# A change to a kernel

A Trainium2 kernel in raw Bass. Each change is traced through the code before it is run; then its result is given, and at the end why.

## The inputs

From the reference program:

~~~python
kernel_name = 'mk_xattn_seq_d2_seqx_r4_15ef7e'
~~~

The reference program's inputs, by name, type and shape:

~~~text
x: float32 [2, 512, 512]
ctx_2048: float32 [2, 1024, 512]
mask_Bx1xSxS2_ff0: float32 [2, 1, 512, 1024]
L0_xattn_Wq: float32 [512, 512]
L0_xattn_bq: float32 [512]
L0_xattn_Wk: float32 [512, 128]
L0_xattn_bk: float32 [128]
L0_xattn_Wv: float32 [512, 128]
L0_xattn_bv: float32 [128]
L0_xattn_Wo: float32 [512, 512]
L0_xattn_bo: float32 [512]
L0_xattn_gamma: float32 [512]
L0_xattn_beta: float32 [512]
L1_xattn_ln1_scale: float32 [512]
L1_xattn_ln1_offset: float32 [512]
L1_xattn_wq1: float32 [512, 2048]
L1_xattn_bq1: float32 [2048]
L1_xattn_wk1: float32 [512, 2048]
L1_xattn_bk1: float32 [2048]
L1_xattn_wv1: float32 [512, 2048]
L1_xattn_bv1: float32 [2048]
L1_xattn_wo1: float32 [2048, 512]
L1_xattn_bo1: float32 [512]
L1_xattn_bias_k1: float32 [1, 1, 16, 128]
L1_xattn_bias_v1: float32 [1, 1, 16, 128]
L1_xattn_ln2_scale: float32 [512]
L1_xattn_ln2_offset: float32 [512]
L1_xattn_wq2: float32 [512, 2048]
L1_xattn_bq2: float32 [2048]
L1_xattn_wk2: float32 [512, 2048]
L1_xattn_bk2: float32 [2048]
L1_xattn_wv2: float32 [512, 2048]
L1_xattn_bv2: float32 [2048]
L1_xattn_wo2: float32 [2048, 512]
L1_xattn_bo2: float32 [512]
L1_xattn_bias_k2: float32 [1, 1, 16, 128]
L1_xattn_bias_v2: float32 [1, 1, 16, 128]
L1_xattn_ln_mlp_scale: float32 [512]
L1_xattn_ln_mlp_offset: float32 [512]
L1_xattn_w_fc1: float32 [512, 2048]
L1_xattn_b_fc1: float32 [2048]
L1_xattn_w_fc2: float32 [2048, 512]
L1_xattn_b_fc2: float32 [512]
~~~

## The kernel

This version passes the check below. Parts that the changes do not touch are left out, as marked.

~~~python
from contextlib import ExitStack
import numpy as np
import concourse.bass as bass
from concourse import mybir
F32 = mybir.dt.float32
F32R = mybir.dt.float32r
BF16 = mybir.dt.bfloat16
F16 = mybir.dt.float16
ALU = mybir.AluOpType
ACT = mybir.ActivationFunctionType
AX = mybir.AxisListType
P = 128
B, L, S, D = 2, 512, 1024, 512
CT, LT, ST = D // P, L // P, S // P
KVH, GROUPS, HD = 8, 4, 16
NH0 = KVH * GROUPS
LAYERS, HEADS, KD = 2, 16, 128
PAIRS = HEADS // 2
F = 2048
FPAIRS = F // 256
SCALE0 = HD ** -0.5
SCALE1 = KD ** -0.5
EPS0, EPS1 = 1e-6, 1e-5
# ... lines 24 to 26 left out
KVP = KVH // 2
UNIT = 2 * GROUPS
UNITS0 = KVP * LT
# ... lines 30 to 36 stand in the diff
S_Q0, S_Q1, S_V2, S_V3, S_T, M_START = 0, 1, 2, 7, (3, 5, 8, 10), 12
V2, V3, PV0, Q0, K0, OUT0 = 0, 1, 2, 3, (4, 5), (6, 7, 8, 9)
Q1, K1, PV1, OUT1, V, M_PAIR = 10, (11, 13), 12, (14, 15, 16, 17), (18, 19), 20
L_V2, L_V3, L_PV0, L_T0, L_T1, L_OUT0, L_T2, L_T3 = 0, 1, 2, 3, 5, (7, 8, 9, 10), 11, 13
L_K0, L_PV1, L_OUT1, L_K1, L_V, M_LAST = (15, 17), 16, (18, 19, 20, 21), (22, 23), (24, 25), 26
E_V2, E_V3, E_PV0, E_T0, E_T1, E_OUT0, E_T2, E_T3 = 0, 1, 2, 3, 5, (7, 8, 9, 14), 10, 12
E_PV1, E_OUT1, M_END = 15, (16, 17, 18, 19), 20
M_S = [M_START0, M_START0 + M_START - 2 + PAIRS * M_PAIR - M_PAIR + M_LAST]
M_LOOP = [m + M_START - 2 for m in M_S]
M_TAIL = [m + (PAIRS - 1) * M_PAIR for m in M_LOOP]
M_B = M_TAIL[-1] + M_END
RING1 = 4
F_Q0, F_K0, F_Q1, F_K1 = 0, (1, 2), 3, (4, 5)
FS_K0, FS_K1, FS_Q0, FS_Q1 = (0, 1), (2, 3), 4, 5
F_PAIR, V_PAIR = 6, 4
X_LAYER = HEADS - 2
QK_B = 1 + LAYERS * PAIRS + FPAIRS // 2
V_B = LAYERS * PAIRS
VO_B = 2 * LAYERS * PAIRS + FPAIRS
ROWS = 2 + LAYERS
TURNS = 1 + LAYERS
TURN_ORDER = (2, 3, 0, 1)
PASSES = ((0, 0), (0, 1), (1, 0))
def build(nc, d):
    with ExitStack() as ctx:
        sems = {}
        def sem(name):
            sems[name] = ctx.enter_context(nc.semaphore(name))
            return sems[name]
        start = (nc.sbuf_base + 31) // 32 * 32
        at = [start]
        def sb(name, shape, dt, n=1):
            size = int(np.prod(shape[1:])) * (2 if dt in (BF16, F16) else 4)
            made = []
            for i in range(n):
                made.append(nc.alloc_sbuf_tensor_at(name if n == 1 else f"{name}{i}", shape, dt, offset=at[0]))
                at[0] += (size + 31) // 32 * 32
            return made[0] if n == 1 else made
        ctxT = sb("ctxT", [P, CT, S], F32R, 2)
# ... lines 76 to 81 stand in the diff
        stg_vo = sb("stg_vo", [P, 2, D], F32)
        bv_row = sb("bv_row", [P, 256], F32)
        ident = sb("ident", [P, P], F32)
# ... lines 85 to 88 left out
        cols0q = sb("cols0q", [P, 4], F32)
# ... lines 90 to 95 left out
        region = at[0]
        q_stack = sb("q_stack", [STACK, NH0, L], BF16)
        k_stack = sb("k_stack", [STACK, KVH, S], BF16)
        v32 = sb("v32", [P, ST, KVH, 2 * HD], F32)
        mask = sb("mask", [P, LT, S], F32)
        loop0 = at[0]
        sm = sb("sm", [P, S], F32, 2)
        p0 = sb("p0", [P, S], F32, 2)
        pt0 = sb("pt0", [P, ST, P], F32, RING)
        small_at = at[0]
        nm0 = sb("nm0", [P, 2], F32)
        z0 = sb("z0", [P, 2, UNIT], F32)
# ... lines 108 to 113 stand in the diff
        at[0] = loop0
# ... lines 115 to 130 stand in the diff
        wo = sb("wo", [P, 2, D], F32R, 2)
        proj = sb("proj", [P, 512], F32, 2)
        cT = [nc.alloc_sbuf_tensor_at(f"cT{i}", [P, L], F32R, offset=at[0] - (2 - i) * 2048) for i in range(2)]
        projected_at = at[0]
        kT = [sb(f"kT{h}_", [P, S], F32R, 2) for h in range(2)]
        qT = [sb(f"qT{h}_", [P, L], F32R, 2) for h in range(2)]
        v = sb("v", [P, ST, 256], F32R, 2)
        p = sb("p", [P, S], F32, 2)
        turned_at = at[0]
        pT = sb("pT", [P, 4, ST * P], F32R, 2)
        pb = sb("pb", [P, 4, ST * P], F32)
        gb = nc.alloc_sbuf_tensor_at("gb", [P, 2, D], F32, offset=at[0] - 4 * ST * P * 4)
        row1 = sb("row1", [P, D], F32)
# ... lines 144 to 149 left out
        ends.append(at[0])
        at[0] = turned_at
        h_tok = sb("h_tok", [P, LT, D], F32)
        h_fea = sb("h_fea", [P, CT, L], F32)
        at[0] = projected_at
        g = sb("g", [P, L], F32, 2)
        gT = [[sb(f"gT{k}{i}_", [P, L], F32R, 2) for i in range(2)] for k in range(2)]
        at[0] = max(at[0], loop0)
        wo_even = sb("wo_even", [P, 2, D], F32R, 2)
        assert at[0] <= turned_at
        w2 = (wo_even, wo)
        assert max(ends) <= nc.sbuf_usable_end, (max(ends), nc.sbuf_usable_end)
# ... lines 162 to 166 left out
        scr_bv = nc.dram_tensor("scr_bv", [LAYERS * PAIRS, 256], F32, kind="Internal").ap()
# ... lines 168 to 170 left out
        mask_in, row_in, rows0_in = sem("mask_in"), sem("row_in"), sem("rows0_in")
        qk_in, vo_in, bv_in = sem("qk_in"), sem("vo_in"), sem("bv_in")
        scr_out, stack_in, stack_rest = sem("scr_out"), sem("stack_in"), sem("stack_rest")
        out_done = sem("out_done")
        const_made, zero_made = sem("const_made"), sem("zero_made")
        in_hi = sem("in_hi")
# ... lines 177 to 183 stand in the diff
        m_filled, m_free = sem("m_filled"), sem("m_free")
        part_done = sem("part_done")
# ... lines 186 to 192 left out
        row_added = sem("row_added")
        var_done, sqrt_done, ln_done = sem("var_done"), sem("sqrt_done"), sem("ln_done")
# ... lines 195 to 216 left out
        def k_half(h, i):
            return [x[:, i * 512:(i + 1) * 512] for x in kT[h]]
# ... lines 219 to 232 left out
        def _(sp):
            def apart():
                sp.sem_inc(apart_sp, 1)
            def load_row(k, i):
                sp.wait_ge(row_added, k + 1)
                sp.dma_start(row[:], d["rows"][i, :].partition_broadcast(P)).then_inc(row_in, 16)
# ... lines 239 to 243 left out
            def load_qk(use, src):
                sp.wait_ge(qk_lo, 2 * use + 2)
                sp.dma_start(stg_qk[:], src).then_inc(qk_in, 16)
# ... lines 247 to 249 left out
            def load_bv(k, f):
                sp.wait_ge(proj_lo, 2 + V_PAIR * k)
                sp.dma_start(bv_row[:], scr_bv[f, :].partition_broadcast(P)).then_inc(bv_in, 16)
# ... lines 253 to 264 left out
            def batch(b, last):
# ... lines 266 to 275 left out
                for i in range(6):
                    sp.wait_ge(part_done, b * 6 + i + 1)
                    scr = scr_k[i, :, :, :] if i < 2 else scr_q[i - 2, :, :, :]
                    sp.dma_start(scr, parts[i % 2][:]).then_inc(scr_out, 16)
                    if i == 0:
                        continue
                    sp.wait_ge(scr_out, 16 * (b * 6 + i + 1))
# ... lines 283 to 286 left out
                    if i == 2:
                        sp.dma_start(x_res[:], d["x"][b, :, :, :]).then_inc(xres_in, 16)
# ... lines 289 to 311 left out
                sp.wait_ge(pv0_done, (b + 1) * (STEPS0 // GROUPS))
                sp.dma_start(gb[:], d["rows0"].partition_broadcast(P)).then_inc(rows0_in, 16)
                load_wqk(1)
                for y in range(LAYERS):
                    f0 = y * PAIRS
# ... lines 317 to 334 left out
                for fp in range(1, FPAIRS):
# ... lines 336 to 338 left out
                    if fp == FPAIRS - 3 and not last:
                        sp.wait_ge(h_lo, CT * (b + 1) * TURNS)
# ... lines 341 to 345 left out
                for lt in range(LT):
                    sp.wait_ge(out_ready, b * LT + lt + 1)
                    sp.dma_start(d["out"][b, :, lt, :], x_res[:, lt, :]).then_inc(out_done, 16)
                sp.wait_ge(out_done, 16 * LT * (b + 1))
                apart()
            for j in range(4):
                sp.sem_inc(moved_in[j], 16)
# ... lines 353 to 360 left out
            sp.dma_start(scr_bv, bvr[:, 0, :]).then_inc(bv_out, 16)
# ... lines 362 to 367 left out
        def _(pool):
# ... lines 369 to 375 left out
            pool.sem_inc(proj_lo, 2)
            pool.sem_inc(qk_lo, 2)
            pool.sem_inc(vo_lo, 1)
            pool.sem_inc(moved_lo, 4)
            pool.sem_inc(row_added, 1)
            def lo(out, x, hi):
                return nc.gpsimd.tensor_tensor(out, x, f32(hi), ALU.subtract)
            def lo_qk(use, slot):
                pool.wait_ge(qk_hi, 2 * use + slot + 1)
                flat = [w[:, slot].rearrange("p c n -> p (c n)") for w in wa]
                lo(flat[1], stg_qk[:, slot, :], flat[0]).then_inc(qk_lo, 1)
            def lo_v(use):
                pool.wait_ge(vo_hi, use + 1)
                flat = wa[1][:, 2].rearrange("p c n -> p (c n)"), wa[0][:, 2].rearrange("p c n -> p (c n)")
                lo(flat[0], stg_vo[:].rearrange("p s n -> p (s n)"), flat[1]).then_inc(vo_lo, 1)
            def lo_o(use, w=wo):
                pool.wait_ge(vo_hi, use + 1)
# ... lines 393 to 400 stand in the diff
            def lo_turn(k):
                for i in range(2):
                    pool.wait_ge(h_hi, CT * k + i + 1)
                    c = TURN_ORDER[i]
                    lo(hT[1][:, c, :], h_fea[:, c, :], hT[0][:, c, :]).then_inc(h_lo, 1)
                pool.wait_ge(h_lo, CT * (k + 1))
            with pool.Fori(0, B) as b:
                pool.wait_ge(in_hi, b * (CT + 2) + 1)
                lo(w0kv[1][:], st_kv[:], w0kv[0][:]).then_inc(kv_lo, 1)
                for c in range(CT - 1):
                    pool.wait_ge(in_hi, b * (CT + 2) + 1 + c + 1)
                    lo(ctxT[1][:, c, :], st_ctx[:, c, :], ctxT[0][:, c, :]).then_inc(ctx_lo, 1)
                lo_w0(b * QK_B, w0q)
                pool.wait_ge(xres_in, 16 * (b + 1))
                pool.wait_ge(row_in, 16 * (2 * b + 1))
                add_row()
                def value_rows(f):
                    y, pr = divmod(f, PAIRS)
                    w, at_bias = wob[f % 2], (4 * y + 3) * HEADS + 2 * pr
                    pool.wait_ge(wob_in[f % 2], 16 * (b * PAIRS + f // 2 + 1))
                    nc.gpsimd.tensor_tensor(w[:], w[:], cols[:, at_bias:at_bias + 2].unsqueeze(2)
                                            .to_broadcast([P, 2, D]), ALU.mult).then_inc(wob_scaled, 1)
                    pool.wait_ge(wob_scaled, b * V_B + f + 1)
                    for s in range(2):
                        nc.gpsimd.tensor_tensor(acc[:, y, :], acc[:, y, :], w[:, s, :], ALU.add).then_inc(acc_done, 1)
# ... lines 426 to 429 left out
                for u in range(UNITS0):
# ... lines 431 to 434 left out
                    nc.gpsimd.tensor_tensor(r0[u % 2][:], rz0[:, u % 2, :].unsqueeze(2).to_broadcast([P, UNIT, HD]),
                                            zero[:].unsqueeze(2).to_broadcast([P, UNIT, HD]), ALU.add)\
                        .then_inc(r0_done, 1)
                for y in range(LAYERS):
                    def lo_proj(k):
                        pool.wait_ge(proj_hi, V0 + k + 1)
                        dst = v_tiles(k)
                        lo(dst[1], proj[k % 2][:].rearrange("p (s n) -> p s n", s=2), dst[0]).then_inc(proj_lo, 1)
                    def lo_moved(x, js):
                        for j in js:
                            pool.wait_ge(moved_hi, 4 * x + j + 1)
                            lo(pT[1][:, j, :], f32(pT[1][:, j, :]), pT[0][:, j, :]).then_inc(moved_lo, 1)
                    def denominators(it, h):
                        hs = slice(h * LT, (h + 1) * LT)
                        pool.wait_ge(px_done, 2 * it + h + 1)
                        nc.gpsimd.tensor_tensor(z[:, hs], sums[:, hs], pext[:, hs], ALU.add).then_inc(z_done, 1)
                    f0 = y * PAIRS
                    x0, h0 = (b * LAYERS + y) * X_LAYER, (b * LAYERS + y) * HEADS
                    V0 = (b * V_B + f0) * V_PAIR
                    if y == 0:
# ... lines 455 to 469 stand in the diff
                        if not first:
                            lo_moved(x - 1, (3,))
                        denominators(b * V_B + f, 0)
                        return f, x
                    def body(pr, first):
                        nonlocal V0
                        f, x = pair(pr, first)
                        if not first:
                            V0 = (b * V_B + f) * V_PAIR
                            lo_proj(2)
                            lo_proj(3)
                        for slot in range(2):
                            lo_qk(b * QK_B + 2 + f, slot)
# ... lines 483 to 487 left out
                        V0 = (b * V_B + f + 1) * V_PAIR
                        lo_proj(0)
                        lo_moved(x + 1, (2,))
                        lo_proj(1)
                    body(0, True)
                    with pool.Fori(1, PAIRS - 1) as pr:
                        body(pr, False)
                    f, x = pair(PAIRS - 1, False)
                    V0 = (b * V_B + f) * V_PAIR
                    for i in range(2):
                        lo_qk(b * QK_B + 2 + f, i)
                        lo_proj(2 + i)
                    lo_o(b * VO_B + 2 * f + 1)
                    denominators(b * V_B + f, 1)
# ... lines 502 to 510 stand in the diff
                    if fp % 2 == 1:
                        lo_qk(b * QK_B + 2 + V_B + fp // 2, 0)
# ... lines 513 to 518 stand in the diff
                return nc.scalar.activation(out, in_, ACT.Copy)
            def split_w0(use, w):
                act.wait_ge(qk_in, 16 * (use + 1))
                copy(w[0][:].rearrange("p (s c) n -> p s (c n)", s=2), stg_qk[:]).then_inc(qk_hi, 2)
            def split_qk(use, slot):
                act.wait_ge(qk_in, 16 * (use + 1))
                copy(wa[0][:, slot].rearrange("p c n -> p (c n)"), stg_qk[:, slot, :]).then_inc(qk_hi, 1)
# ... lines 526 to 535 left out
            def turn_hi(k):
                for i, c in enumerate(TURN_ORDER):
                    act.wait_ge(h_done, CT * k + i + 1)
                    copy(hT[0][:, c, :], h_fea[:, c, :]).then_inc(h_hi, 1)
            with act.Fori(0, B) as b:
# ... lines 541 to 550 left out
                act.wait_ge(x_lo, 2 * (b + 1))
# ... lines 552 to 554 left out
                def wide(i, n, col, scale):
                    act.wait_ge(bank_filled, nb + n + 1)
                    act.wait_ge(bank_free, nb + n + 2)
                    if i >= 2:
                        act.wait_ge(part_done, b * 6 + i - 1)
                        act.wait_ge(scr_out, 16 * (b * 6 + max(i - 1, 2)))
                    nc.scalar.activation(tmp0[i % 2][:], ps_m[n % 2][:], ACT.Identity, bias=col, scale=scale)
                    nc.scalar.activation(parts[i % 2][:, 0, :], ps_m[n % 2][:], ACT.Identity, bias=col,
                                         scale=scale).then_inc(bank_free, 1)
                    act.wait_ge(bank_free, nb + n + 3)
                    act.sem_inc(wide_done, 1)
                nb = b * U_B
                for i in range(2):
                    wide(i, i, cols0[:, 4:5], 1.0)
                wide(2, P_Q[0], cols0q[:, 0:1], SCALE0)
                for i in range(1, 3):
                    wide(2 + i, P_Q[i], cols0q[:, i:i + 1], SCALE0)
                t0 = b * STEPS0
                def exp0(t):
# ... lines 574 to 579 left out
                    col = (i % GROUPS) * 2 + i // GROUPS
                    nc.scalar.activation(p0[t % 2][:], sm[t % 2][:], ACT.Exp, bias=nm0[:, t % 2:t % 2 + 1],
                                         scale=-1.0, accum_out=z0[:, u % 2, col:col + 1]).then_inc(exp0_done, 1)
                def copied0(t, q):
                    if t >= RING:
                        act.wait_ge(pv0_done, b * (STEPS0 // GROUPS) + t // GROUPS - 1)
                    act.wait_ge(t0_filled[q], t0 + t + 1)
                    copy(pt0[t % RING][:, 4 * q:4 * q + 4, :], ps_t[q][:].rearrange("p (s n) -> p s n", s=4))\
# ... lines 588 to 600 stand in the diff
                        copy(rb0[u % 2][:], ps_m[u % 2][:, P:2 * P]).then_inc(rb0_done, 1)
                act.wait_ge(rb0_filled, b * UNITS0 + UNITS0)
                copy(rb0[1][:], ps_m[1][:, P:2 * P]).then_inc(rb0_done, 1)
                act.wait_ge(row_added, b * ROWS + 2)
# ... lines 605 to 607 left out
                for y in range(LAYERS):
                    def hi_proj(n, k):
                        act.wait_ge(m_free, rt + n + RING1 + 1)
                        copy(v_tiles(k)[0], proj[k % 2][:].rearrange("p (s n) -> p s n", s=2)).then_inc(proj_hi, 1)
                    def hi_column(n, kind, h, dst):
                        act.wait_ge(m_filled, rt + n + 1)
                        act.sem_inc(apart_act, 1)
# ... lines 615 to 624 left out
                    def turned(n, t):
                        for q in range(2):
                            act.wait_ge(m_filled, rt + n + q + 1)
                            copy(turned_in(pT[0], q, t % LT), turned_from(bank1(n + q))).then_inc(t_hi, 1)
                    def hi_moved(x, js):
                        for j in js:
                            act.wait_ge(moved_in[j], 64 * (x + 1) + 16)
                            copy(pT[0][:, j, :], f32(pT[1][:, j, :])).then_inc(moved_hi, 1)
                    def extra_weights(h):
                        hs = slice(h * LT, (h + 1) * LT)
                        nc.scalar.activation(pext[:, hs], nm[:, hs], ACT.Exp).then_inc(px_done, 1)
                    def hi_c(n):
                        act.wait_ge(proj_lo, V0 + V_PAIR + 2)
                        act.wait_ge(m_filled, rt + n + 1)
                        copy(cT[0][:], bank1(n)[:]).then_inc(c_hi, 1)
                    f0 = y * PAIRS
                    x0, h0 = (b * LAYERS + y) * X_LAYER, (b * LAYERS + y) * HEADS
                    T = (b * V_B + f0) * STEPS
                    V0 = (b * V_B + f0) * V_PAIR
                    rt = b * M_B
                    at_cols = y * 4 * HEADS
                    s0 = M_S[y]
                    if y == 0:
                        split_qk(b * QK_B + 1, 0)
                        split_qk(b * QK_B + 1, 1)
                        split_v(b * VO_B)
                        root(b * ROWS)
                        for i in range(2):
                            hi_column(M_K0[i], 1, 0, k_half(0, i))
# ... lines 654 to 684 stand in the diff
                        it = b * V_B + f
                        T, V0 = it * STEPS, it * V_PAIR
# ... lines 687 to 689 left out
                        if not first:
                            hi_moved(x - 1, (3,))
                            exp_moved(4, x)
                            hi_proj(n + V2, 2)
                            exp_moved(5, x)
                            hi_proj(n + V3, 3)
# ... lines 696 to 703 stand in the diff
                        if not first:
                            hi_c(n + PV0)
                        hi_column(n + Q0, 0, 0, q_all(0))
# ... lines 707 to 715 stand in the diff
                        exp_moved(10, x + 1)
                        hi_c(n + PV1)
                        exp_moved(11, x + 1)
                        extra_weights(0)
                        hi_column(n + K1[1], 1, 1, k_half(1, 1))
                        hi_moved(x + 1, (0, 1))
                        hi_proj(n + V[0], 0)
                        hi_moved(x + 1, (2,))
                        hi_proj(n + V[1], 1)
                    body(0, True)
                    with act.Fori(1, PAIRS - 1) as pr:
                        body(pr, False)
                    f, x = f0 + PAIRS - 1, x0 + X_LAYER
                    it = b * V_B + f
                    T, V0, rt = it * STEPS, it * V_PAIR, b * M_B
                    n = M_TAIL[y]
                    more = y + 1 < LAYERS
                    at_cols = (y + 1) * 4 * HEADS
                    hi_moved(x - 1, (3,))
                    exp_moved(4, x)
                    split_qk(b * QK_B + 2 + f, 0)
                    hi_proj(n + L_V2, 2)
# ... lines 738 to 781 left out
        def _(pe):
# ... lines 783 to 803 left out
            def turn(k, src, ready=None):
                for lt in range(LT):
                    if ready is not None:
                        pe.wait_ge(ln_done, ready + lt + 1)
# ... lines 808 to 812 left out
            def apart():
                pe.sem_inc(apart_pe, 1)
            pe.wait_ge(const_made, 2)
            pe.sem_inc(mlp_out, 2)
            with pe.Fori(0, B) as b:
# ... lines 818 to 829 left out
                for c in range(CT):
                    if c < CT - 1:
                        pe.wait_ge(ctx_lo, b * (CT - 1) + c + 1)
                    else:
                        pe.wait_ge(x_lo, 2 * b + 1)
# ... lines 835 to 838 left out
                def project_q0(i):
                    free(nb + P_Q[i])
                    passes(ps_m[P_Q[i] % 2][:], lambda x, c: w0q[x][:, c, i * P:(i + 1) * P],
                           lambda y, c: hT[y][:, c, :], CT).then_inc(bank_filled, 1)
                def project_v0(i):
                    free(nb + P_V[i])
                    for s in range(2):
                        st = 2 * i + s
                        mm = passes(ps_m[P_V[i] % 2][:, s * 256:(s + 1) * 256],
# ... lines 848 to 861 stand in the diff
                pe.wait_ge(v32_done, b * 5 + 5)
                apart()
                t0, u0, g0 = b * STEPS0, b * UNITS0, b * (STEPS0 // GROUPS)
                def place(t):
                    kp, lt = divmod(t // UNIT, LT)
                    return 2 * kp + t % UNIT // GROUPS, lt, t % GROUPS
                def scores0(t):
# ... lines 869 to 871 left out
                    for n in range(2):
                        mm = nc.tensor.matmul(ps_s[t % 2][:, n * 512:(n + 1) * 512],
                                              q_stack[:, kv * GROUPS + gr, lt * P:(lt + 1) * P],
# ... lines 875 to 887 left out
                def values0(t, i):
# ... lines 889 to 892 left out
                    if i == 0:
                        for q in range(2):
                            pe.wait_ge(t0_copied[q], t0 + t + GROUPS)
# ... lines 896 to 934 left out
                for y in range(LAYERS):
# ... lines 936 to 964 left out
                    def turned(n, t):
                        pe.wait_ge(exp_done, T + t + 1)
                        for q in range(2):
                            free1(n + q)
                            for s in range(4):
                                st = 4 * q + s
                                mm = nc.tensor.transpose(bank1(n + q)[:, s * P:(s + 1) * P],
                                                         p[t % 2][:, st * P:(st + 1) * P], ident[:])
                            mm.then_inc(m_filled, 1)
# ... lines 974 to 994 left out
                    f0 = y * PAIRS
                    it = b * V_B + f0
                    x0, h0 = (b * LAYERS + y) * X_LAYER, (b * LAYERS + y) * HEADS
                    T, V0, rt = it * STEPS, it * V_PAIR, b * M_B
                    s0 = M_S[y]
                    if y == 0:
                        pe.wait_ge(qk_lo, 2 * (b * QK_B + 1) + 4)
# ... lines 1002 to 1033 left out
                    def body(pr, first):
                        nonlocal T, V0, rt
                        f, x = f0 + pr, x0 + 2 * pr
                        it = b * V_B + f
# ... lines 1038 to 1052 left out
                        pe.wait_ge(qk_lo, 2 * (b * QK_B + 2 + f) + 3)
                        project_q(n + Q0, 0)
                        pe.wait_ge(qk_lo, 2 * (b * QK_B + 2 + f) + 4)
# ... lines 1056 to 1076 left out
                    it = b * V_B + f
# ... lines 1078 to 1097 left out
                    if more:
                        pe.wait_ge(qk_lo, 2 * (b * QK_B + 2 + f) + 4)
# ... lines 1100 to 1115 left out
                def hidden(fp):
                    slot = fp % 2
                    pe.wait_ge(qk_lo, 2 * (b * QK_B + 1 + V_B + fp // 2) + slot + 3)
# ... lines 1119 to 1143 left out
        def _(dve):
# ... lines 1145 to 1149 left out
            def apart():
                dve.sem_inc(apart_dve, 1)
            sub = ALU.subtract
            dve.sem_inc(bank_free, 2)
            dve.sem_inc(m_free, RING1)
            dve.sem_inc(pb_done, 2)
            dve.sem_inc(g_lo, 2)
            dve.sem_inc(batch_done, 1)
            dve.wait_ge(const_in, 16 * 6)
            nc.vector.tensor_scalar(cols0q[:], cols0[:, 0:4], SCALE0, None, ALU.mult).then_inc(cols_scaled, 1)
# ... lines 1160 to 1162 left out
            nc.vector.tensor_tensor(bvr[:, 0, :], bvr[:, 0, :], bvr[:, 1, :], sub).then_inc(bv_made, 1)
            dve.wait_ge(col_done, LAYERS)
            def summed(add, free, n):
                for lt in range(LT + 1):
                    if lt < LT:
                        add(lt)
                    if lt > 0:
                        dve.wait_ge(free, n + lt)
                        apart()
# ... lines 1172 to 1183 stand in the diff
                link(nc.vector.tensor_tensor(lnv[:, 3, :], lnv[:, 2, :], lnv[:, 1, :], ALU.add))
                link(nc.vector.reciprocal(lnv[:, 4, :], lnv[:, 3, :]))
            def normal(out, lt):
                return nc.vector.tensor_scalar(out[:, lt, :], x_res[:, lt, :], mean_var[:, lt, 0:1],
                                               lnv[:, 4, lt:lt + 1], sub, ALU.mult)
            def tokens_normal():
                for lt in range(LT):
                    normal(h_tok, lt).then_inc(ln_done, 1)
            def features(k, col):
# ... lines 1193 to 1196 left out
                for i, c in enumerate(TURN_ORDER):
                    dve.wait_ge(turn_filled, CT * k + i + 1)
                    nc.vector.tensor_scalar(h_fea[:, c, :], turned_bank(c), column(0, c), column(1, c),
                                            ALU.mult, ALU.add).then_inc(h_done, 1)
# ... lines 1201 to 1204 left out
            with dve.Fori(0, B) as b:
# ... lines 1206 to 1208 left out
                nc.vector.tensor_tensor(ctxT[1][:, CT - 1, :], st_ctx[:, CT - 1, :], f32(ctxT[0][:, CT - 1, :]), sub)\
                    .then_inc(x_lo, 1)
                dve.wait_ge(in_hi, (b + 1) * (CT + 2))
                nc.vector.tensor_tensor(hT[1][:], st_x[:], f32(hT[0][:]), sub).then_inc(x_lo, 1)
                def three_parts(i):
                    dve.wait_ge(wide_done, b * 6 + i + 1)
                    apart()
                    t, u, part = tmp0[i % 2][:], tmp_lo[:], parts[i % 2]
                    link(nc.vector.tensor_tensor(u, t, part[:, 0, :], sub))
# ... lines 1218 to 1230 stand in the diff
                        of = v32[:, 2 * i:2 * i + 2, :, :].rearrange("p s (k e) d -> p s k e d", e=2)[:, :, :, e, :]
                        nc.vector.tensor_tensor(
                            of[:, :, :, e * HD:(e + 1) * HD],
                            bank.rearrange("p s (k e d) -> p s k e d", e=2, d=HD)[:, :, :, e, :],
                            bv0[:].rearrange("p (k e d) -> p k e d", e=2, d=HD)[:, :, e, :].unsqueeze(1)
# ... lines 1236 to 1243 stand in the diff
                def maxima0(t):
                    lt, i = t // UNIT % LT, t % 2
# ... lines 1246 to 1248 left out
                    apart()
                    nc.vector.tensor_tensor_reduce(sm[i][:], ps_s[i][:], mask[:, lt, :], -1.0, 3.0e38,
                                                   ALU.add, ALU.min, nm0[:, i:i + 1]).then_inc(max0_done, 1)
                def copied0(t, q):
                    if t >= RING:
                        dve.wait_ge(pv0_done, b * (STEPS0 // GROUPS) + t // GROUPS - 1)
                    dve.wait_ge(t0_filled[q], t0 + t + 1)
                    nc.vector.tensor_copy(pt0[t % RING][:, 4 * q:4 * q + 4, :],
# ... lines 1257 to 1262 left out
                def normalised(u):
                    kp, lt = divmod(u, LT)
                    dve.wait_ge(rb0_done, u0 + u + 1)
                    nc.vector.tensor_tensor(aT0[:, kp, lt * P:(lt + 1) * P], ps_m[u % 2][:, 0:P], rb0[u % 2][:],
# ... lines 1267 to 1280 stand in the diff
                        normalised(t // UNIT - 1)
                normalised(UNITS0 - 1)
                n0 = nb + U_PROJ0
                dve.wait_ge(row_added, b * ROWS + 2)
                def add_out(lt):
                    dve.wait_ge(bank_filled, n0 + lt + 1)
                    nc.vector.tensor_tensor(x_res[:, lt, :], ps_m[lt % 2][:], x_res[:, lt, :], ALU.add)\
                        .then_inc(bank_free, 1)
                summed(add_out, bank_free, n0 + 2)
                for y in range(LAYERS):
                    def column(kind, h):
                        return cols[:, bass.ds(at_cols + kind * HEADS + h, 1)]
                    def lo_column(n, k, kind, h, dst):
                        dve.wait_ge(col_hi, F0 + k + 1)
                        nc.vector.scalar_tensor_tensor(out=dst[1], in0=bank1(n)[:], scalar=column(kind, h),
                                                       in1=f32(dst[0]), op0=ALU.add, op1=sub).then_inc(m_free, 1)
                    def add_bv(n, k):
                        dve.wait_ge(m_filled, rt + n + 1)
                        dve.wait_ge(proj_lo, V0 + k + 1)
                        nc.vector.tensor_tensor(proj[k % 2][:].rearrange("p (s n) -> p s n", s=2),
                                                bank1(n)[:].rearrange("p (s n) -> p s n", s=2),
                                                bv_row[:].unsqueeze(1).to_broadcast([P, 2, 256]), ALU.add)\
                            .then_inc(m_free, 1)
                    def maxima(t):
                        i = t % STEPS
                        dve.wait_ge(s_filled, T + t + 1)
                        nc.vector.tensor_reduce(nmx[:, i:i + 1], ps_s[t % 2][:], AX.X, ALU.max, negate=True)\
                            .then_inc(raw_done, 1)
                        dve.wait_ge(raw_done, T + t + 1)
                        nc.vector.tensor_scalar(nm[:, i:i + 1], nmx[:, i:i + 1], 0.0, SCALE1,
                                                ALU.min, ALU.mult).then_inc(nm_done, 1)
                    def turned(n, t, k):
                        for q in range(2):
                            dve.wait_ge(t_hi, h0 + k + 2 * (t % LT) + q + 1)
                            nc.vector.tensor_tensor(turned_in(pT[1], q, t % LT), turned_from(bank1(n + q)),
                                                    f32(turned_in(pT[0], q, t % LT)), sub).then_inc(m_free, 1)
# ... lines 1317 to 1328 left out
                    def denominators(h):
                        hs = slice(h * LT, (h + 1) * LT)
                        dve.wait_ge(z_done, 2 * it + h + 1)
                        nc.vector.reciprocal(r[:, hs], z[:, hs]).then_inc(den_done, 1)
                    def output(ns, h, lts):
                        dve.wait_ge(den_done, 2 * it + h + 1)
                        for n, lt in zip(ns, lts):
                            dve.wait_ge(m_filled, rt + n + 1)
                            t = h * LT + lt
                            nc.vector.scalar_tensor_tensor(
                                out=x_res[:, lt, :], in0=bank1(n)[:], scalar=r[:, t:t + 1],
                                in1=x_res[:, lt, :], op0=ALU.mult, op1=ALU.add).then_inc(m_free, 1)
                    f0 = y * PAIRS
                    it = b * V_B + f0
                    x0, h0 = (b * LAYERS + y) * X_LAYER, (b * LAYERS + y) * HEADS
                    F0, T, V0, rt = it * F_PAIR, it * STEPS, it * V_PAIR, b * M_B
# ... lines 1345 to 1354 stand in the diff
                            for lt in range(LT):
                                mm = nc.vector.scalar_tensor_tensor(
                                    out=x_res[:, lt, :], in0=x_res[:, lt, :], scalar=col[:, lt:lt + 1],
                                    in1=gb[:, i, :], op0=op, op1=(ALU.mult, ALU.add)[i])
# ... lines 1359 to 1394 stand in the diff
                    maxima(4)
                    blocks(4, x0)
                    maxima(5)
                    blocks(5, x0)
                    dve.wait_ge(row_added, b * ROWS + 3 + y)
                    apart()
                    def body(pr, first):
                        nonlocal it, F0, T, V0, rt, at_cols
                        f, x = f0 + pr, x0 + 2 * pr
                        it = b * V_B + f
                        F0, T, V0, rt = (it + 1) * F_PAIR, it * STEPS, it * V_PAIR, b * M_B + pr * M_PAIR
                        n = M_LOOP[y]
                        at_cols = y * 4 * HEADS + pr * 2 + 2
                        if first:
                            denominators(0)
                            lo_c(n + PV0, 2 * pr)
                        else:
                            maxima(4)
                            add_bv(n + V2, 2)
                            maxima(5)
# ... lines 1415 to 1443 left out
                        dve.wait_ge(bv_in, 16 * (it + 2))
# ... lines 1445 to 1449 left out
                    it = b * V_B + f0 + PAIRS - 1
# ... lines 1451 to 1456 left out
                    maxima(4)
                    add_bv(n + L_V2, 2)
                    maxima(5)
                    add_bv(n + L_V3, 3)
                    maxima(6)
                    maxima(7)
                    denominators(0)
                    lo_c(n + (L_PV0 if more else E_PV0), HEADS - 2)
                    turned(n + (L_T0 if more else E_T0), 4, LT * 2)
                    turned(n + (L_T1 if more else E_T1), 5, LT * 2)
                    lts = LT if more else LT - 1
                    output(out0[:lts], 0, range(lts))
                    turned(n + (L_T2 if more else E_T2), 6, LT * 2)
                    turned(n + (L_T3 if more else E_T3), 7, LT * 2)
                    if more:
                        lo_column(n + L_K0[0], FS_K0[0], 1, 0, k_half(0, 0))
                    else:
                        output(out0[lts:], 0, range(lts, LT))
                    denominators(1)
                    lo_c(n + (L_PV1 if more else E_PV1), HEADS - 1)
# ... lines 1477 to 1483 stand in the diff
                    for i in range(2):
                        dve.wait_ge(g_hi, (b * FPAIRS + fp) * 2 + i + 1)
                        nc.vector.tensor_tensor(gT[fp % 2][i][1][:], g[i][:], f32(gT[fp % 2][i][0][:]), sub)\
                            .then_inc(g_lo, 1)
                dve.wait_ge(row_added, b * ROWS + 5)
                dve.wait_ge(mlp_out, FPAIRS * (b + 1) + 2)
                for lt in range(LT):
                    nc.vector.tensor_tensor(x_res[:, lt, :], ps_s[lt // 2][:, (lt % 2) * 512:(lt % 2 + 1) * 512],
                                            x_res[:, lt, :], ALU.add).then_inc(out_ready, 1)
                dve.wait_ge(out_ready, LT * (b + 1))
                dve.sem_inc(batch_done, 1)
                assert step[1] == DVE_B, step
# ... lines 1496 to 1543 left out
~~~

## The check

Each version is built for the chip and then run in the instruction-level simulator with its race detector on. The run must end, and the outputs must be finite and agree with the reference within bounds. A version can fail by a data race, a semaphore race, a deadlock, NaN or inf, wrong values, a read of memory that it has not written, or a refusal by the build. The simulator fills memory that was never written with NaN and refuses most reads of bytes that still belong to an earlier tile.

## Change 1, to the kernel above

~~~diff
--- before.py
+++ after.py
@@ -30,7 +30,7 @@
 STEPS0 = UNITS0 * UNIT
 RING = 2 * GROUPS
 STEPS = 2 * LT
-P_V, P_Q = (2, 3, 5, 6), (4, 7, 8, 9)
+P_V, P_Q = (3, 4, 6, 7), (2, 5, 8, 9)
 U_PROJ0, U_MLP = 10, 2 * FPAIRS
 U_B = U_PROJ0 + LT + U_MLP
 M_K0, M_K1, M_V, M_START0 = (0, 1), (2, 3), (4, 5), 6
@@ -76,6 +76,7 @@
         hT = sb("hT", [P, CT, L], F32R, 2)
         aT0 = nc.alloc_sbuf_tensor_at("aT0", [P, KVP, L], F32, offset=at[0] - 2 * CT * L * 4)
         w0o = nc.alloc_sbuf_tensor_at("w0o", [P, KVP, D], F32, offset=at[0] - CT * L * 4)
+        bvr = nc.alloc_sbuf_tensor_at("bvr", [LAYERS * PAIRS, 2, 256], F32, offset=at[0])
         x_res = sb("x_res", [P, LT, D], F32)
         row = sb("row", [P, D], F32)
         stg_qk = sb("stg_qk", [P, 2, CT * 256], F32)
@@ -108,6 +109,7 @@
         rz0 = sb("rz0", [P, 2, UNIT], F32)
         r0 = sb("r0", [P, UNIT, HD], F32, 2)
         rb0 = sb("rb0", [P, P], F32, 2)
+        wob_at = at[0]
         wob = sb("wob", [P, 2, D], F32, 2)
         acc = sb("acc", [P, LAYERS, D], F32)
         ends = [at[0]]
@@ -115,16 +117,15 @@
         w0q = sb("w0q", [P, CT, D], F32R, 2)
         w0kv = sb("w0kv", [P, CT, 256], F32R, 2)
         inputs_at = at[0] + 4096
-        at[0] = small_at - (RING // 2) * ST * P * 4
+        at[0] = wob_at
         parts = sb("parts", [P, 3, 512], BF16, 2)
+        tmp_lo = sb("tmp_lo", [P, 512], F32)
         tmp0 = sb("tmp0", [P, 512], F32, 2)
-        tmp_lo = sb("tmp_lo", [P, 512], F32)
-        assert at[0] <= small_at
+        assert at[0] <= ends[0]
         at[0] = inputs_at
         st_ctx = sb("st_ctx", [P, CT, S], F32)
         st_x = sb("st_x", [P, CT, L], F32)
         st_kv = sb("st_kv", [P, CT, 256], F32)
-        bvr = sb("bvr", [LAYERS * PAIRS, 2, 256], F32)
         ends.append(at[0])
         at[0] = region
         wa = sb("wa", [P, 3, CT, 256], F32R, 2)
@@ -177,7 +178,7 @@
         kv_lo, ctx_lo, x_lo = sem("kv_lo"), sem("ctx_lo"), sem("x_lo")
         cols_scaled = sem("cols_scaled")
         wide_done = sem("wide_done")
-        qk_hi, qk_lo = sem("qk_hi"), sem("qk_lo")
+        qk_hi, qk_lo, w0q_lo = sem("qk_hi"), sem("qk_lo"), sem("w0q_lo")
         vo_hi, vo_lo = sem("vo_hi"), sem("vo_lo")
         bank_filled = sem("bank_filled")
         bank_free = sem("bank_free")
@@ -393,8 +394,11 @@
                 lo(w[1][:], stg_vo[:], w[0][:]).then_inc(vo_lo, 1)
             def lo_w0(use, w):
                 pool.wait_ge(qk_hi, 2 * use + 2)
-                flat = [t[:].rearrange("p (s c) n -> p s (c n)", s=2) for t in w]
-                lo(flat[1], stg_qk[:], flat[0]).then_inc(qk_lo, 2)
+                staged = stg_qk[:].rearrange("p s (c n) -> p (s c) n", n=D)
+                for i, n in enumerate((slice(0, P), slice(P, D))):
+                    lo(w[1][:, :, n], staged[:, :, n], w[0][:, :, n]).then_inc(w0q_lo, 1)
+                pool.wait_ge(w0q_lo, 2 * b + 2)
+                pool.sem_inc(qk_lo, 2)
             def add_row(of=row):
                 nc.gpsimd.tensor_tensor(x_res[:], x_res[:], of[:].unsqueeze(1).to_broadcast([P, LT, D]),
                                         ALU.add).then_inc(row_added, 1)
@@ -455,15 +459,14 @@
                         lo_qk(b * QK_B + 1, 0)
                         lo_qk(b * QK_B + 1, 1)
                         lo_v(b * VO_B)
+                    lo_turn(b * TURNS + y)
                     lo_proj(0)
-                    if y == 0:
-                        lo_proj(1)
-                    lo_turn(b * TURNS + y)
+                    lo_proj(1)
                     pool.wait_ge(ln_done, (b * 3 + y + 1) * LT)
                     pool.wait_ge(row1_made, LAYERS * b + y + 1)
                     add_row(rows1[y])
-                    for k in range(1 + (y == 0), V_PAIR):
-                        lo_proj(k)
+                    lo_proj(2)
+                    lo_proj(3)
                     def pair(pr, first):
                         f = f0 + pr
                         x = x0 + 2 * pr
@@ -502,9 +505,6 @@
                     if y + 1 < LAYERS:
                         lo_v(b * VO_B + 2 * f + 2)
                 lo_turn(b * TURNS + 2)
-                pool.wait_ge(ln_done, (b * 3 + 3) * LT)
-                pool.wait_ge(row_in, 16 * (2 * b + 2))
-                add_row()
                 lo_o(b * VO_B + 2 * V_B, w2[0])
                 lo_o(b * VO_B + 2 * V_B + 1, w2[1])
                 for fp in range(1, FPAIRS - 1):
@@ -513,6 +513,13 @@
                     lo_o(b * VO_B + 2 * V_B + fp + 1, w2[(fp + 1) % 2])
                     if fp % 2 == 1:
                         lo_qk(b * QK_B + 2 + V_B + fp // 2, 1)
+                    if fp == 2:
+                        pool.wait_ge(ln_done, (b * 3 + 3) * LT)
+                        pool.wait_ge(row_in, 16 * (2 * b + 2))
+                    if 2 <= fp < 2 + LT:
+                        lt = fp - 2
+                        of_row = nc.gpsimd.tensor_tensor(x_res[:, lt, :], x_res[:, lt, :], row[:], ALU.add)
+                of_row.then_inc(row_added, 1)
         @block.scalar
         def _(act):
             def copy(out, in_):
@@ -588,13 +595,12 @@
                         .then_inc(t0_copied[q], 1)
                 exp0(0)
                 exp0(1)
-                wide(5, P_Q[3], cols0q[:, 3:4], SCALE0)
                 for t in range(STEPS0):
-                    if t == RING // 2:
-                        act.wait_ge(scr_out, 16 * 6 * (b + 1))
                     copied0(t, 0)
                     if t + 2 < STEPS0:
                         exp0(t + 2)
+                    if t == GROUPS:
+                        wide(5, P_Q[3], cols0q[:, 3:4], SCALE0)
                     if t % UNIT == GROUPS - 1 and t > UNIT:
                         u = t // UNIT - 1
                         act.wait_ge(rb0_filled, b * UNITS0 + u + 1)
@@ -654,31 +660,29 @@
                         for i in range(2):
                             hi_column(M_K1[i], 1, 1, k_half(1, i))
                     root(b * ROWS + 1 + y)
-                    if y == 0:
-                        for i in range(2):
-                            hi_proj(M_V[i], i)
-                    else:
+                    if y > 0:
                         for i in range(2):
                             hi_column(M_TAIL[0] + L_K1[i], 1, 1, k_half(1, i))
-                        hi_proj(M_TAIL[0] + L_V[0], 0)
                     turn_hi(b * 3 + y)
-                    if y > 0:
-                        hi_proj(M_TAIL[0] + L_V[1], 1)
+                    for i in range(2):
+                        hi_proj(M_V[i] if y == 0 else M_TAIL[0] + L_V[i], i)
                     hi_column(s0 + S_Q0, 0, 0, q_all(0))
                     hi_column(s0 + S_Q1, 0, 1, q_all(1))
                     exp(0)
                     exp(1)
                     hi_proj(s0 + S_V2, 2)
                     turned(s0 + S_T[0], 0)
+                    turned(s0 + S_T[1], 1)
                     exp(2)
-                    turned(s0 + S_T[1], 1)
                     exp(3)
                     extra_weights(0)
                     hi_proj(s0 + S_V3, 3)
                     turned(s0 + S_T[2], 2)
                     turned(s0 + S_T[3], 3)
                     exp(4)
+                    split_qk(b * QK_B + 2 + f0, 0)
                     exp(5)
+                    split_qk(b * QK_B + 2 + f0, 1)
                     def body(pr, first):
                         nonlocal T, V0, rt, at_cols
                         f, x = f0 + pr, x0 + 2 * pr
@@ -696,8 +700,9 @@
                         else:
                             hi_c(n + PV0)
                         exp_moved(6, x)
-                        split_qk(b * QK_B + 2 + f, 0)
-                        split_qk(b * QK_B + 2 + f, 1)
+                        if not first:
+                            split_qk(b * QK_B + 2 + f, 0)
+                            split_qk(b * QK_B + 2 + f, 1)
                         exp_moved(7, x)
                         extra_weights(1)
                         split_o(b * VO_B + 2 * f + 1)
@@ -707,9 +712,11 @@
                         hi_column(n + K0[0], 1, 0, k_half(0, 0))
                         hi_moved(x, (0,))
                         hi_column(n + K0[1], 1, 0, k_half(0, 1))
-                        hi_moved(x, (1, 2, 3))
+                        hi_moved(x, (1, 2) if first else (1, 2, 3))
                         exp_moved(8, x + 1)
                         hi_column(n + Q1, 0, 1, q_all(1))
+                        if first:
+                            hi_moved(x, (3,))
                         exp_moved(9, x + 1)
                         split_v(b * VO_B + 2 * f + 2)
                         hi_column(n + K1[0], 1, 1, k_half(1, 0))
@@ -848,14 +855,16 @@
                                     lambda x, c: ctxT[x][:, c, st * P:(st + 1) * P],
                                     lambda y, c: w0kv[y][:, c, :], CT)
                     mm.then_inc(bank_filled, 1)
+                pe.wait_ge(x_lo, 2 * b + 2)
+                pe.wait_ge(w0q_lo, 2 * b + 1)
+                project_q0(0)
                 for i in range(2):
                     project_v0(i)
-                pe.wait_ge(x_lo, 2 * b + 2)
-                pe.wait_ge(qk_lo, 2 * (b * QK_B) + 4)
-                project_q0(0)
+                pe.wait_ge(w0q_lo, 2 * b + 2)
+                project_q0(1)
                 for i in range(2, 4):
                     project_v0(i)
-                for i in range(1, 4):
+                for i in range(2, 4):
                     project_q0(i)
                 pe.wait_ge(stack_in, 16 * 18 * (b + 1))
                 pe.wait_ge(v32_even, 4 * (b + 1))
@@ -1172,12 +1181,11 @@
                         mm = nc.vector.bn_stats(stats[:, lt - 1, :], x_res[:, lt - 1, :])
                 link(mm)
                 apart()
-            def norm(k, eps, between):
+            def norm(k, eps):
                 for lt in range(LT):
                     mm = nc.vector.bn_aggr(mean_var[:, lt, :], stats[:, lt, :])
                 link(mm)
                 nc.vector.tensor_scalar(lnv[:, 0, :], mean_var[:, :, 1], eps, 0.25, ALU.add, ALU.mult).then_inc(var_done, 1)
-                between()
                 dve.wait_ge(sqrt_done, k + 1)
                 link(nc.vector.reciprocal(lnv[:, 2, :], lnv[:, 1, :]))
                 link(nc.vector.tensor_tensor(lnv[:, 2, :], lnv[:, 2, :], lnv[:, 0, :], ALU.mult))
@@ -1218,13 +1226,13 @@
                     link(nc.vector.tensor_copy(part[:, 1, :], u))
                     nc.vector.tensor_tensor(part[:, 2, :], u, part[:, 1, :], sub).then_inc(part_done, 1)
                     dve.wait_ge(part_done, b * 6 + i + 1)
-                for i in range(2):
-                    three_parts(i)
                 nc.vector.memset(v32[:], 0.0).then_inc(v32_done, 1)
                 dve.wait_ge(v32_done, b * 5 + 1)
+                for i in range(3):
+                    three_parts(i)
                 for i in range(4):
                     if i == 2:
-                        three_parts(2)
+                        three_parts(3)
                     dve.wait_ge(bank_filled, nb + P_V[i] + 1)
                     bank = ps_m[P_V[i] % 2][:].rearrange("p (s n) -> p s n", s=2)[:, :, P:256]
                     for e in range(2):
@@ -1236,8 +1244,7 @@
                             .to_broadcast([P, 2, KVP, HD]), ALU.add).then_inc((v32_even, v32_done)[e], 1)
                     dve.wait_ge(v32_done, b * 5 + i + 2)
                     dve.sem_inc(bank_free, 1)
-                for i in range(3, 5):
-                    three_parts(i)
+                three_parts(4)
                 dve.wait_ge(mask_in, 16 * (b + 1))
                 apart()
                 t0, u0 = b * STEPS0, b * UNITS0
@@ -1267,14 +1274,12 @@
                                             ALU.mult).then_inc(a0_done, 1)
                 for t in range(2):
                     maxima0(t)
-                three_parts(5)
                 for t in range(STEPS0):
-                    if t == RING // 2:
-                        dve.wait_ge(scr_out, 16 * 6 * (b + 1))
-                        apart()
                     if t + 2 < STEPS0:
                         maxima0(t + 2)
                     copied0(t, 1)
+                    if t == GROUPS + 1:
+                        three_parts(5)
                     if t % UNIT == UNIT - 1:
                         inverse(t // UNIT)
                     if t % UNIT == GROUPS and t > UNIT:
@@ -1345,10 +1350,7 @@
                     at_cols = y * 4 * HEADS
                     s0 = M_S[y]
                     if y == 0:
-                        def k0():
-                            for i in range(2):
-                                lo_column(M_K0[i], FS_K0[i], 1, 0, k_half(0, i))
-                        norm(b * ROWS, EPS0, k0)
+                        norm(b * ROWS, EPS0)
                         dve.wait_ge(rows0_in, 16 * (b + 1))
                         apart()
                         for i, (col, op) in enumerate(((mean_var[:, :, 0], sub), (lnv[:, 4, :], ALU.mult))):
@@ -1359,36 +1361,30 @@
                             link(mm)
                             if i == 0:
                                 for j in range(2):
-                                    lo_column(M_K1[j], FS_K1[j], 1, 1, k_half(1, j))
+                                    lo_column(M_K0[j], FS_K0[j], 1, 0, k_half(0, j))
                         apart()
                         for lt in range(LT):
                             mm = nc.vector.bn_stats(stats[:, lt, :], x_res[:, lt, :])
                         link(mm)
                         apart()
-                    def v01():
-                        if y == 0:
-                            dve.wait_ge(bv_in, 16 * (it + 1))
-                            for i in range(2):
-                                add_bv(M_V[i], i)
-                    norm(b * ROWS + 1 + y, EPS1, v01)
+                    norm(b * ROWS + 1 + y, EPS1)
                     tokens_normal()
-                    if y > 0:
-                        for i in range(2):
-                            lo_column(M_TAIL[0] + L_K1[i], FS_K1[i], 1, 1, k_half(1, i))
-                        dve.wait_ge(bv_in, 16 * (it + 1))
-                        add_bv(M_TAIL[0] + L_V[0], 0)
+                    k1, v01 = (M_K1, M_V) if y == 0 else [[M_TAIL[0] + n for n in ns] for ns in (L_K1, L_V)]
+                    for i in range(2):
+                        lo_column(k1[i], FS_K1[i], 1, 1, k_half(1, i))
                     features(b * TURNS + y, y * 2 * CT)
-                    if y > 0:
-                        add_bv(M_TAIL[0] + L_V[1], 1)
+                    dve.wait_ge(bv_in, 16 * (it + 1))
+                    for i in range(2):
+                        add_bv(v01[i], i)
                     lo_column(s0 + S_Q0, FS_Q0, 0, 0, q_all(0))
                     lo_column(s0 + S_Q1, FS_Q1, 0, 1, q_all(1))
                     maxima(0)
                     maxima(1)
                     add_bv(s0 + S_V2, 2)
+                    maxima(2)
                     turned(s0 + S_T[0], 0, 0)
-                    maxima(2)
+                    maxima(3)
                     turned(s0 + S_T[1], 1, 0)
-                    maxima(3)
                     add_bv(s0 + S_V3, 3)
                     turned(s0 + S_T[2], 2, 0)
                     turned(s0 + S_T[3], 3, 0)
@@ -1477,7 +1473,7 @@
                     if more:
                         lo_column(n + L_K0[1], FS_K0[1], 1, 0, k_half(0, 1))
                     summed(lambda lt: output(out1[lt:lt + 1], 1, [lt]), m_free, rt + out1[0] + RING1)
-                norm(b * ROWS + 3, EPS1, lambda: None)
+                norm(b * ROWS + 3, EPS1)
                 tokens_normal()
                 features(b * TURNS + 2, LAYERS * 2 * CT)
                 for fp in range(FPAIRS):
~~~

### Trace

1. The diff, in its order.
- P_V and P_Q renumber the ps_m fills.
- `bvr` moves onto the first bytes of x_res.
- `wob_at` is recorded. parts, tmp_lo and tmp0 move there from the upper half of pt0.
- Semaphore w0q_lo is added, and lo_w0 splits into two column ranges.
- The pool's per-layer order becomes turn, V0, V1, row, V2, V3. The last row add is split over fp 2..5.
- ACT: wide(5) moves to t=4, V0/V1 follow turn_hi, T1 precedes exp(2), the first split_qk is earlier, hi_moved(3) is later.
- PE: Q0 moves before V0, and Q1 before V2.
- DVE: the order of v32, parts, K0, K1, V01 and maxima changes; the scr_out wait is dropped.

2. Projection numbers. PE issues K 0,1; Q0 2; V 3,4; Q1 5; V 6,7; Q2 8; Q3 9. This equals P_Q=(2,5,8,9) and P_V=(3,4,6,7), so the parity of each bank agrees with the fill.

3. Can bank_free increments from ACT and DVE mix? It starts at 2.
- wide(2) waits nb+4, so both K banks are free, and gives 5.
- DVE reaches V bank 3 only after three_parts(2), which waits wide_done 3. It raises the count to 6 and 7.
- wide(3) on n=5 waits 7 and gives 8. DVE at i=2 runs three_parts(3), which waits wide_done 4, before freeing 6 and 7 (9, 10).
- wide(4) waits 10 and wide(5) waits 11.

Every increment has one owner at its value. No cycle appears: wide(3) needs frees 3 and 4, which precede three_parts(3) on DVE.

4. Bytes of the new scratch, from loop0. sm and p0 take 16384 and pt0 takes 32768, so small_at=49152. nm0 32, z0 64, rz0 64, r0 1024 and rb0 1024 give wob_at=51360. parts run to 57504, tmp_lo to 59552 and tmp0 to 63648. wob takes 8192 and acc 4096, also ending at 63648. The assert holds with equality.

5. Which inputs lie there? inputs_at=24576+4096=28672. st_ctx ends at 45056, st_x at 53248 and st_kv at 57344. So parts[0] covers the end of st_x, and both parts touch st_kv. ACT first writes them in wide(0), after `act.wait_ge(x_lo, 2 * (b + 1))`, and DVE gives x_lo after reading st_x. The pool's st_kv read precedes its ctx_lo increments, which PE awaits before the K fills that wide(0) awaits. tmp_lo would have hit the old bvr, and bvr has moved away. These inputs close.

6. Are wob and acc safe? SP issues the scratch stores and waits `scr_out` up to 16*(b*6+6) at i=5. A wob load issued after that loop follows every read of parts, tmp0 and tmp_lo. The wob loads are not printed, nor is the initial write of acc, which now shares exactly the bytes of tmp0. An early fill of acc by the pool would collide with tmp0 in wide(3..5). The printed pool adds wait for wob_in first. This remains an open exposure rather than a shown fault.

7. bvr over x_res. Readers are DVE's subtraction and the SP store with bv_out. x_res is loaded at i==2 of batch 0. The wait on bv_out falls in omitted lines; scr_bv must be complete before load_bv, but where that wait stands is unprinted. This cannot be settled further.

8. w0q_lo. staged is [P,4,512], since each 1024-element row holds two c blocks; slices 0:128 and 128:512 match w[1][:, :, n]. PE's Q0 waits 2b+1 and uses columns 0:128. Q1 waits 2b+2 and uses 128:256. The pool then gives qk_lo its 2, so use 1's load still sees 4. The pool waits before that sequencer increment, so it does not outrun the data.

9. wide(5) at t=4. ACT has done copied0(4) and exp0(6). It waits part_done 6b+4 and scr_out 16*(6b+4), both independent of later steps. DVE at t=5 runs three_parts(5) after maxima0(7), which of ACT's exponentials needs none later than exp0(5). Bank 9 is ps_m[1]. Unit 1's values need ACT copies at t≥8, issued after wide(5), so no early overwrite occurs. Q3 serves kv 6 and 7, whose scores start at t=96. Where PE waits for stack_rest is left out. The dropped t==RING//2 waits guarded pt0[4..7], which parts no longer overlay. tmp0[1] and parts[1] from part 3 are covered by the same two waits.

10. v32 memset first: v32_done 5b+1, then i+2; counts are unchanged.

11. Layer prologue. DVE frees K0, K1, V, Q in ring order, as the numbering 0..7 asks. V fills 4 and 5 need K0 freed, which happens before the second norm. PE's turn needs ln_done from tokens_normal, now before K1. ACT's K1 hi waits only m_filled 2,3. hi_proj(V) now follows turn_hi, and add_bv follows features. The pool's lo_turn precedes lo_proj(0). All three engines keep the same sequence, with no crossing. S_V2's add waits proj_lo V0+3, reached by lo_proj(0).

12. maxima(2) before T0's lo part: scores(2) needs exp(0), already done. PE would block only if scores(2) followed V3 (n=7, needs bank 3 free). That placement is in omitted lines, but T0 and T1 (3..6) need only V1, Q0, Q1 and V2 freed. ACT's T1 before exp(2) needs exp(1) only.

13. Early split_qk writes wa[0]. ACT has already awaited m_filled for Q1, so PE's reads of K0, K1, Q0 and Q1 are complete. stg_qk comes with qk_in. Would SP first wait for something after exp(4)? SP's pair lines are omitted, so this stays open.

14. hi_moved(3) in the first pair now follows Q1's column (n=10), still before PV1 (n=12). moved_hi stays in j order.

15. Row add: fp runs 1..6, so lt 0..3 are all added at fp 2..5, and ln_done is awaited first. Only the last add carries row_added. The Trainium skill's GPSIMD page says each core takes instructions in its own order and completion needs all eight, so the last completion covers the earlier adds. The slices are disjoint, so the no-barrier warning does not apply. DVE waits b*ROWS+5, the same count as before.

16. Removing `between` from norm leaves the link count unchanged, so the `step[1] == DVE_B` assert is undisturbed.

17. Weighing. No printed line breaks. The riskiest new access is the parts/tmp0 overlay of wob and acc; for wob the closing line is SP's `sp.wait_ge(scr_out, 16 * (b * 6 + i + 1))` at i=5, provided the loads follow it. The unprinted first write of acc is the main doubt, and would show as a data race. The earlier split_qk comes second. The forecast is a pass, with moderate confidence.

Verdict before the run: it passes the check (chance of passing: 66 in 100).

### Result

The version passed the check. It also gave the right result on a Trainium2 chip.

## Why change 1 passed

A near version read memory that it had not written, or went out of bounds:

~~~text
RuntimeError: Attempt to read data for sbuf tensor bvr_110 (id: 67) accessed memory that's potentially conflicting with
  - tmp_lo_104 (line 72, 
~~~

From that version to this one:

~~~diff
--- before.py
+++ after.py
@@ -77,4 +77,5 @@
         aT0 = nc.alloc_sbuf_tensor_at("aT0", [P, KVP, L], F32, offset=at[0] - 2 * CT * L * 4)
         w0o = nc.alloc_sbuf_tensor_at("w0o", [P, KVP, D], F32, offset=at[0] - CT * L * 4)
+        bvr = nc.alloc_sbuf_tensor_at("bvr", [LAYERS * PAIRS, 2, 256], F32, offset=at[0])
         x_res = sb("x_res", [P, LT, D], F32)
         row = sb("row", [P, D], F32)
@@ -126,5 +127,4 @@
         st_x = sb("st_x", [P, CT, L], F32)
         st_kv = sb("st_kv", [P, CT, 256], F32)
-        bvr = sb("bvr", [LAYERS * PAIRS, 2, 256], F32)
         ends.append(at[0])
         at[0] = region
~~~

Change 1 moves the scratch to `wob_at`. Counted from `loop0`, that is 51360. `parts` ends at 57504 and `tmp_lo` fills 57504 to 59552. The near version kept `bvr` after `st_kv`, at 57344 to 59392, so `tmp_lo` overlaps it by 1888 bytes and `parts[1]` by 160. Its run was refused on a read of `bvr` that conflicts with `tmp_lo`, which fits this overlap. The message is cut off before it names the reader. Likely it is `sp.dma_start(scr_bv, bvr[:, 0, :])`, which no printed line orders before the first write of `tmp_lo` in `three_parts(0)`.

The line that keeps it right is `bvr = nc.alloc_sbuf_tensor_at("bvr", [LAYERS * PAIRS, 2, 256], F32, offset=at[0])`, placed before `x_res`. `bvr` then takes the first 2048 of the 8192 bytes of `x_res`. The printed load of `x_res` is issued only at `if i == 2:`, after `sp.wait_ge(part_done, b * 6 + i + 1)`. DVE's subtraction on `bvr` stands ahead of the parts in its program. Whether a wait on `bv_out` precedes that load is not printed. The deciding rule comes from the message and the check: the simulator refuses most reads, under the old name, of bytes handed to another tensor. The Trainium skill's DMA page adds that issue order on one queue does not order completion.

The trace in hindsight. Step 5 decided it: "tmp_lo would have hit the old bvr, and bvr has moved away". The recount agrees: 57504 lies inside 57344 to 59392. `parts[1]` would have hit it too, by 160 bytes. Steps 6, 7, 9, 12 and 13 rest on left-out lines and say so: the first write of `acc`, the wait on `bv_out`, the place of `stack_rest`, the place of scores(2) on PE, and SP's loads in the pair. The simulator's pass settles these for its run only, and the chip's right result adds one run there. Step 17 ranked the `wob` and `acc` overlay as riskiest, while the near version's run failed at `bvr`, whose new place step 7 left open.

To carry over. When scratch moves within a hand-laid SBUF region, add up the byte range of every tensor at the new place, small one-time staging tensors included. For each overlap, find the completion wait between the old tensor's last read, a DMA store among them, and the new tensor's first write.
